# A change to a kernel

A Trainium2 kernel in raw Bass for eight cores. Each change is traced through the code before it is run; then its result is given, and at the end why.

## The inputs

From the reference program:

~~~python
kernel_name = 'mk_flamingo_gated_d4_seqx_r8_3bc8b9'
~~~

The reference program's inputs, by name, type and shape, before any split over the cores:

~~~text
x: float32 [16, 64, 512]
ctx_4096: float32 [16, 64, 512]
mask_1x1xSxS2_ff0: float32 [1, 1, 64, 64]
g_xattn: float32 [4]
g_ffn: float32 [4]
L0_xattn_Wq: float32 [512, 512]
L0_xattn_bq: float32 [512]
L0_xattn_Wk: float32 [512, 512]
L0_xattn_bk: float32 [512]
L0_xattn_Wv: float32 [512, 512]
L0_xattn_bv: float32 [512]
L0_ffn_router_w: float32 [8, 512]
L0_ffn_router_b: float32 [8]
L0_ffn_A: float32 [8, 16, 512]
L0_ffn_Bm: float32 [8, 512, 16]
L1_xattn_Wq: float32 [512, 512]
L1_xattn_Wk: float32 [512, 128]
L1_xattn_Wv: float32 [512, 128]
L1_xattn_Wo: float32 [512, 512]
L1_ffn_W: float32 [512, 512]
L1_ffn_bias: float32 [512]
L1_ffn_A: float32 [16, 16, 512]
L1_ffn_Bf: float32 [16, 512, 16]
L1_ffn_coeffs: float32 [16]
L1_ffn_scales: float32 [16]
L2_xattn_q_proj_w: float32 [4096, 512]
L2_xattn_k_proj_w: float32 [1024, 512]
L2_xattn_v_proj_w: float32 [1024, 512]
L2_xattn_o_proj_w: float32 [512, 4096]
L2_xattn_q_norm_w: float32 [128]
L2_xattn_k_norm_w: float32 [128]
L2_ffn_w_gate: float32 [1376, 512]
L2_ffn_w_up: float32 [1376, 512]
L2_ffn_w_down: float32 [512, 1376]
L3_xattn_Wq: float32 [1536, 512]
L3_xattn_Wk: float32 [384, 512]
L3_xattn_Wv: float32 [384, 512]
L3_xattn_Wo: float32 [512, 1536]
L3_ffn_w_gate_up: float32 [2752, 512]
L3_ffn_w_down: float32 [512, 1376]
~~~

## The kernel

This version passes the check below. Parts that the changes do not touch are left out, as marked.

~~~python
from contextlib import ExitStack
import numpy as np
import concourse.bass as bass
from concourse import mybir
F32 = mybir.dt.float32
F32R = mybir.dt.float32r
ALU = mybir.AluOpType
ACT = mybir.ActivationFunctionType
AX = mybir.AxisListType
CORES = 8
P = 128
B, S, D = 16, 64, 512
TOK = B * S
T = TOK // P
KC = D // P
HALF = TOK // 2
OWN_B = B // CORES
assert OWN_B * S == P and T == CORES
EPS = 1e-5
L0_H, L0_HD = 16, 32
HT = L0_H // 4
PAIRS = L0_H // 2
E_BUFS = 3
F0_E, F0_R, F0_SCALING = 8, 16, 8.0 / 16
F0_N = F0_E + P
# ... lines 26 to 28 left out
FF_CUTS = [(0, 512), (512, 512), (1024, FF - 1024)]
FF_BLOCKS = -(-FF // P)
REP = 4
L2_KV, L2_HD = 8, 128
L3_KV, L3_HD = 4, 96
L3_KVD = L3_KV * L3_HD
PIECE = 2048
# ... lines 36 to 42 stand in the diff
    gate_up = [(f"{m}{c}", i, KC * n) for c, (_, n) in enumerate(FF_CUTS) for i, m in enumerate("gu")]
    down = [(f"d{c}", 2, -(-n // P) * D) for c, (_, n) in enumerate(FF_CUTS)]
    return gate_up + down
FF_PIECES = ff_pieces()
FF_COLS = sum(n for _, _, n in FF_PIECES)
def plan_stream():
# ... lines 49 to 52 left out
    queue = pieces("l0v", "l1kv", "l2k0", "l2k1") + f2("g0", "u0", "g1", "g2") + pieces("f0", "l1q") + f2("u1", "d0", "d1")
# ... lines 54 to 58 left out
    return queue + pieces(*(f"f3{n}" for n, _, _ in FF_PIECES))
# ... lines 60 to 62 left out
def piece_size(name):
    sizes = {"l1kv": 2 * KC * P, "f0": KC * F0_N + D} | {f"l3kv{i}": KC * L3_KVD for i in range(2)}
    sizes |= {f"l3q{j}": KC * REP * L3_HD for j in range(L3_KV)} | {f"f3{n}": size for n, _, size in FF_PIECES}
    return sizes.get(name, PIECE)
CONST, CONST_COLS = {}, 0
for _n, _w in [("ident", P), ("swap", P), ("pair", P), ("ones", P), ("before", F0_E * F0_E), ("parity", 2)]:
# ... lines 69 to 78 stand in the diff
    parts = {}
    for name, shape in sizes.items():
        n = int(np.prod(shape))
        part = region[:, at:at + n]
        if len(shape) > 1:
# ... lines 84 to 88 left out
class Ring:
    def __init__(self, psum, banks, ready, drained):
        self.psum, self.banks, self.ready, self.drained = psum, banks, ready, drained
        self.at, self.n = {}, 0
    def fill(self, pe, key):
        n, depth = self.n, len(self.banks)
        self.at[key] = n
        self.n += 1
        if n >= depth:
            pe.wait_ge(self.drained[n % depth], n // depth)
        return self.psum[:, self.banks[n % depth], :]
    def filled(self, eng, key):
        n = self.at[key]
        eng.wait_ge(self.ready, n + 1)
        return self.psum[:, self.banks[n % len(self.banks)], :]
    def bank(self, key):
        return self.psum[:, self.banks[self.at[key] % len(self.banks)], :]
    def out(self, key):
        return self.drained[self.at[key] % len(self.banks)]
    def copied(self, eng, key):
        n, depth = self.at[key], len(self.banks)
        eng.wait_ge(self.drained[n % depth], n // depth + 1)
def build(nc, x_d, ctx_d, l0w_d, stream_d, f2_d, params_d, consts_d, out):
# ... lines 112 to 119 left out
    with ExitStack() as top:
        def sb(name, shape, dt=F32, scope=top):
            return scope.enter_context(nc.sbuf_tensor(name, shape, dt))
        def sem(name):
            return top.enter_context(nc.semaphore(name))
# ... lines 125 to 128 left out
        ctx_own = sb("ctx_own", [P, KC, P])
        consts = sb("consts", [P, CONST_COLS])
        params = sb("params", [P, PARAM_COLS])
# ... lines 132 to 140 left out
        er_w = sb("er_w", [P, 2])
        qk_norm = sb("qk_norm", [P, 1])
# ... lines 143 to 147 left out
        l0_mx = sb("l0_mx", [P, S])
        l0_mxb = sb("l0_mxb", [P, S])
# ... lines 150 to 160 left out
        m, _ = carve(area_ar, {"ctx_hi": (KC, TOK), "ctx_lo": (KC, TOK), "xa_hi": (KC, HALF), "xa_lo": (KC, HALF),
                               "wk_hi": (KC, D), "wk_lo": (KC, D), "wq_hi": (KC, D), "wq_lo": (KC, D)})
        ctx_hi, ctx_lo, xa_hi, xa_lo = m["ctx_hi"], m["ctx_lo"], m["xa_hi"], m["xa_lo"]
        wk_hi, wk_lo, wq_hi, wq_lo = m["wk_hi"], m["wk_lo"], m["wq_hi"], m["wq_lo"]
        m, b0 = carve(area_b, {"k": (HT, TOK), "q": (2, TOK), "e": (E_BUFS, 2, T, S), "own": (L0_H, S)})
        l0_k, l0_q, l0_e, l0_own = m["k"], m["q"], m["e"], m["own"]
        m, _ = carve(area_b, {"x": (T - 1, D)}, 14 * TOK)
        x_others = m["x"]
# ... lines 169 to 176 left out
        m, _ = carve(area_b, {"ctx": (KC, TOK), "wk": (KC, D), "wq": (KC, D)})
        ctx_in, wk_in, wq_in = m["ctx"], m["wk"], m["wq"]
# ... lines 179 to 181 left out
        l1, a1 = carve(area_a, {"k": (2, P), "vt": (P,), "v": (OWN_B, 4, 2 * L1_HD), "q": (L1_REP, P), "d": (4, 2 * L1_REP, S),
                                "pt": (4, L1_REP, P), "o": (L1_REP, P), "xa": (2, P), "y": (D,),
                                "mx": (4, 8), "sm": (4, 8), "rs": (4, 8)}, a0)
        f0, _ = carve(area_a, {"h": (P,), "logit": (F0_E,), "p": (F0_E,), "m": (1,), "beats": (F0_E, F0_E), "ties": (F0_E, F0_E),
                               "rank": (F0_E,), "w": (F0_E,), "hw": (P,), "t": (P,)}, a1)
        l0o, a1o = carve(area_a, {"v": (D,), "out": (D,)}, a1)
        assert a1o <= 12 * TOK
        l0_v, l0_out = l0o["v"], l0o["out"]
        l2, a5 = carve(area_a, {"q": (L2_KV, REP, P), "qs": (2, REP, L2_HD), "d": (2, REP, S), "pt": (2, 2, P), "o": (2, REP, P), "sq": (REP, L2_HD),
                                "ss": (L2_KV, REP), "rms": (L2_KV, REP), "rq": (L2_KV, REP), "mx": (2, REP), "sm": (2, REP), "rs": (2, REP)}, a0)
        ff, a2 = carve(area_a, {"e": (2, D), "h": (3, D), "t": (FF_BLOCKS, P)}, a0)
        m, a3 = carve(area_ar, {"hi": (FF_BLOCKS, P), "lo": (FF_BLOCKS, P), "x_hi": (KC, P), "x_lo": (KC, P)}, a2)
# ... lines 194 to 198 left out
        f2_w, f2_t = area_b, area_br
        def const(name):
            at, n = CONST[name]
            return consts[:, at:at + n]
# ... lines 203 to 209 stand in the diff
        wq_in_sem = [sem(f"wq_in{i}") for i in range(2)]
        ring_in = [sem(f"ring_in{i}") for i in range(SLOTS)]
        f2_in = [sem(f"f2_in{i}") for i in range(len(FF_PIECES))]
        wk_hi_done, wq_hi_done, ctx_hi_done = sem("wk_hi_done"), sem("wq_hi_done"), sem("ctx_hi_done")
        wk_ready, wq_ready, ctx_ready = sem("wk_ready"), sem("wq_ready"), sem("ctx_ready")
        exponent_ready, var_ready, rstd_ready, xn_ready, x_hi_done = (sem(n) for n in ("exponent_ready", "var_ready", "rstd_ready", "xn_ready", "x_hi_done"))
        tanh_ready, er_ready = sem("tanh_ready"), sem("er_ready")
        l0_first_ready, l0_m_ready, mx_ready, l0_exp, l0_added, l0_own_ready = (sem(n) for n in ("l0_first_ready", "l0_m_ready", "mx_ready", "l0_exp", "l0_added", "l0_own_ready"))
        l0_below_ready, l0_f_ready, l0_part_ready, l0_fs_ready, l0_p_ready = (sem(f"l0_{n}") for n in ("below_ready", "f_ready", "part_ready", "fs_ready", "p_ready"))
        pool_chain = sem("pool_chain")
        f0_shifted, f0_exp, f0_hw_ready = sem("f0_shifted"), sem("f0_exp"), sem("f0_hw_ready")
        v_zeroed, zeroed, zeros_read = sem("v_zeroed"), sem("zeroed"), sem("zeros_read")
        l2_k_meaned, l2_rk_ready, l2_ks_ready, qk_ready = (sem(n) for n in ("l2_k_meaned", "l2_rk_ready", "l2_ks_ready", "qk_ready"))
        l1_exp, l1_p_ready = sem("l1_exp"), sem("l1_p_ready")
        l2_squared, l2_meaned, l2_rq_ready, l2_shifted, l2_exp, l2_p_ready, l2_o_read = (sem(f"l2_{n}") for n in ("squared", "meaned", "rq_ready", "shifted", "exp", "p_ready", "o_read"))
        l3_xs_ready, l3_exp, l3_p_ready, l3_o_read = (sem(f"l3_{n}") for n in ("xs_ready", "exp", "p_ready", "o_read"))
        abs_ready, abs_row_ready, w_scaled = sem("abs_ready"), sem("abs_row_ready"), sem("w_scaled")
        rounded, f2_ready = sem("rounded"), sem("f2_ready")
        f2_x_hi, f2_h_hi, ff_d_read = sem("f2_x_hi"), sem("f2_h_hi"), sem("ff_d_read")
        dve_chain = sem("dve_chain")
        stored = sem("stored")
        gemm = Ring(psum, (0, 1), sem("gemm_ready"), [sem(f"gemm_drained{i}") for i in range(2)])
        turn = Ring(psum, (4, 5), sem("turn_ready"), [sem(f"turn_drained{i}") for i in range(2)])
        quad = Ring(psum, (2, 3, 6, 7), sem("quad_ready"), [sem(f"quad_drained{i}") for i in range(4)])
        last_read = {}
        f2_mats = [[i for i, (_, m, _) in enumerate(FF_PIECES) if m == k] for k in range(3)]
        def tile_rows(t):
            return X[:, :] if t == 0 else x_others[:, t - 1, :]
        def l0_xt(t):
# ... lines 239 to 245 stand in the diff
            n = i % SLOTS
            return ring[:, n, :] if n < RING else ring_more[:, n - RING, :]
        block = top.enter_context(nc.Block())
        @block.tensor
        def _(pe):
            ident, ones, swap, pair = (const(n) for n in ("ident", "ones", "swap", "pair"))
            def product(dst, terms, first=True, last=True):
                for n, (lhs, rhs) in enumerate(terms):
                    mm = nc.tensor.matmul(dst, lhs, rhs, start=first and n == 0, stop=last and n == len(terms) - 1)
                return mm
            def split_terms(a, b):
                return [(a[0], b[0]), (a[0], b[1]), (a[1], b[0])]
            def weights(name):
                i = piece_at[name]
                pe.wait_ge(ring_in[i % SLOTS], 16 * (i // SLOTS + 1))
                return slot(i)
            def read_by(name, ring_):
                last_read[piece_at[name]] = (ring_.ready, ring_.n)
# ... lines 264 to 267 left out
            def turn_x(i):
                for half in range(2):
# ... lines 270 to 272 left out
                    pe.wait_ge(xn_ready, T + 2 * (i - 1) + half + 1)
# ... lines 274 to 280 left out
            def l0_terms(hi, lo, w_hi, w_lo, kc, ht, half):
                w = tuple(a[:, kc, ht * P:(ht + 1) * P] for a in (w_hi, w_lo))
                x = tuple(a[:, kc, half * HALF:(half + 1) * HALF] for a in (hi, lo))
                return split_terms(w, x)
            pe.wait_ge(zeroed, 1)
            for _ in range(START_WARM):
                mm = nc.tensor.matmul(psum[:, turn.banks[0], :], xn[:, 0, 0:P], xn[:, 0, :], start=True, stop=True)
            mm.then_inc(zeros_read, 1)
            first = [(ht, half) for ht in range(2) for half in range(2)]
            dsts = [quad.fill(pe, ("l0k", *at)) for at in first]
            for kc in range(KC):
                pe.wait_ge(wk_ready, kc + 1)
                pe.wait_ge(ctx_ready, kc + 1)
                for dst, at in zip(dsts, first):
                    mm = product(dst, l0_terms(ctx_hi, ctx_lo, wk_hi, wk_lo, kc, *at), kc == 0, kc == KC - 1)
                    if kc == KC - 1:
                        mm.then_inc(quad.ready, 1)
            def l0_keys(ht, half):
                dst = gemm.fill(pe, ("l0k", ht, half))
                terms = [t for kc in range(KC) for t in l0_terms(ctx_hi, ctx_lo, wk_hi, wk_lo, kc, ht, half)]
                product(dst, terms).then_inc(gemm.ready, 1)
            def l0_turn(t):
                dst = turn.fill(pe, ("l0x", t))
                pe.wait_ge(xn_ready, t + 1)
# ... lines 305 to 321 stand in the diff
                    if t % 4 == 0:
                        (quad if ht < 2 else gemm).copied(pe, ("l0k", ht, t // 4))
                        gemm.copied(pe, ("l0q", ht, t // 4))
                    for r in range(4):
                        part = slice(32 * r, 32 * r + 32)
                        for b in range(2):
                            tok = slice(t * P + b * S, t * P + (b + 1) * S)
                            mm = nc.tensor.matmul(dst[r][b * S:(b + 1) * S, t * S:(t + 1) * S], l0_k[part, ht, tok], l0_q[part, ht % 2, tok],
# ... lines 330 to 370 stand in the diff
                p = PAIRS - 2 + r // 2
                e = l0_e[:, p % E_BUFS, r % 2, :, :].rearrange("p t q -> p (t q)")
                mm = nc.tensor.matmul(dst, pair, e, start=r == 0, stop=r == 3)
                if r == 2:
# ... lines 375 to 380 stand in the diff
                dst = ring_.fill(pe, key) if chunks[0] == 0 else ring_.bank(key)
                mm = product(dst, [(ctx_own[:, kc, :], w[:, kc * D:(kc + 1) * D]) for kc in chunks], chunks[0] == 0, chunks[-1] == KC - 1)
                if chunks[-1] == KC - 1:
                    mm.then_inc(ring_.ready, 1)
                    read_by(f"l2{m}{half}", ring_)
            def l2_swap(half):
                dst = gemm.fill(pe, ("l2vs", half))
                l2_v_ring(half).copied(pe, ("l2v", half))
                nc.tensor.matmul(dst, swap, l2_v[:, 4 * half:4 * half + 4, :].rearrange("p j d -> p (j d)"), start=True, stop=True).then_inc(gemm.ready, 1)
            def l2_turn_keys(half):
                dst = turn.fill(pe, ("l2kt", half))
                pe.wait_ge(l2_ks_ready, half + 1)
# ... lines 393 to 399 stand in the diff
                rows_h = slice(h % 4 * L0_HD, (h % 4 + 1) * L0_HD)
                pe.wait_ge(l0_p_ready, max(1, h // 4))
                for b in range(2):
                    part = slice(b * S, (b + 1) * S)
                    mm = nc.tensor.matmul(dst[b][rows_h, h // 4 * S:(h // 4 + 1) * S], l0_v[part, h * L0_HD:(h + 1) * L0_HD], l0_own[part, h, :],
# ... lines 405 to 429 stand in the diff
            w = weights("f0")
            dst = gemm.fill(pe, "f0y")
# ... lines 432 to 438 stand in the diff
            turned(2)
            for r in range(L1_REP):
                mm = product(dst[:, r * P:(r + 1) * P], [(w[:, kc * D + r * P:kc * D + (r + 1) * P], xT[:, kc, :]) for kc in range(KC)])
            mm.then_inc(gemm.ready, 1)
            read_by("l1q", gemm)
            dst = [quad.fill(pe, ("l1s", g)) for g in range(4)]
# ... lines 445 to 453 left out
            l2_rows(gemm, "v", 1)
# ... lines 455 to 477 left out
            product(dst, [(l1["o"][:, r, :], w[:, r * D:(r + 1) * D]) for r in range(L1_REP)]).then_inc(gemm.ready, 1)
# ... lines 479 to 490 left out
            product(dst, [(l1["xa"][:, c, :], w[:, KC * F1_ER + c * D:KC * F1_ER + (c + 1) * D]) for c in range(2)], first=False).then_inc(gemm.ready, 1)
# ... lines 492 to 506 left out
            def attention(layer, a, hd, groups, p_ready, o_read):
# ... lines 508 to 514 left out
                def scores(j):
# ... lines 516 to 526 left out
                for j in range(groups):
# ... lines 528 to 531 left out
                    product(dst[:, 0:n_q], [(xT[:, kc, :], w[:, kc * n_q:(kc + 1) * n_q]) for kc in range(KC)]).then_inc(quad.ready, 1)
# ... lines 533 to 575 left out
            def feed_forward(layer):
                split = layer == 2
                def matrix(name):
                    if split:
                        i, _, at, n, _ = f2_at[name]
# ... lines 581 to 586 left out
                def gate_up(c):
                    n = FF_CUTS[c][1]
                    for m in "gu":
# ... lines 590 to 592 left out
                        product(dst[:, 0:n], [(x[:, kc, :], w[:, kc * n:(kc + 1) * n]) for kc in range(KC) for x in xs]).then_inc(quad.ready, 1)
# ... lines 594 to 603 left out
                def down(c):
# ... lines 605 to 609 left out
                    last = c == len(FF_CUTS) - 1
# ... lines 611 to 643 left out
            l3_kv(0, (ctx_own, ctx_own))
# ... lines 645 to 648 left out
            for i in range(2):
                read_by(f"l3kv{i}", quad)
# ... lines 651 to 657 left out
            feed_forward(3)
        @block.sync
        def _(sp):
            for kc in range(KC):
# ... lines 662 to 676 stand in the diff
                    n = piece_size(name)
# ... lines 678 to 684 stand in the diff
                    if name == "g1":
                        sp.wait_ge(xn_ready, T)
                    if name == "u1":
                        sp.wait_ge(gemm.ready, gemm.at[("l0s", HT - 1, 3)] + 1)
                    if name == "u2":
                        sp.wait_ge(l0_p_ready, 3)
                    sp.dma_start(f2_w[:, at:at + n], f2_d[:, col:col + n]).then_inc(f2_in[i], 16)
            gemm.copied(sp, ("fy", 3))
            sp.dma_start(out, X[:, :]).then_inc(stored, 16)
            sp.wait_ge(stored, 16)
        @block.gpsimd
        def _(pool):
            nc.gpsimd.memset(minus_half[:, :], -0.5).then_inc(exponent_ready, 1)
            def rest(hi_done, ready, lo, src, hi):
                for kc in range(KC):
                    pool.wait_ge(hi_done, kc + 1)
                    nc.gpsimd.tensor_tensor(lo[:, kc, :], src[:, kc, :], hi[:, kc, :], ALU.subtract).then_inc(ready, 1)
            def root(i, at, n=1):
                pool.wait_ge(var_ready, i + 1)
                nc.gpsimd.tensor_tensor(ln_rstd[:, at:at + n], ln_ve[:, at:at + n], minus_half[:, 0:n], ALU.pow).then_inc(rstd_ready, 1)
            pool.wait_ge(exponent_ready, 1)
# ... lines 706 to 713 stand in the diff
                nonlocal adds
                adds += 1
                ins.then_inc(pool_chain, 1)
                pool.wait_ge(pool_chain, adds)
            def l0_total(ht):
# ... lines 719 to 725 left out
                link(nc.gpsimd.tensor_tensor(both, both, l0_add[:, 1, :, :], ALU.add))
                for n in (4, 2):
                    link(nc.gpsimd.tensor_tensor(both[:, 0:n, :], both[:, 0:n, :], both[:, n:2 * n, :], ALU.add))
# ... lines 729 to 735 left out
            def l2_key_norm(half):
                (gemm, quad)[half].copied(pool, ("l2k", half))
                nc.gpsimd.tensor_scalar(l2_kms[:, half, :], l2_kss[:, half, :], 1.0 / L2_HD, EPS, ALU.mult, ALU.add).then_inc(l2_k_meaned, 1)
# ... lines 739 to 742 left out
                nc.gpsimd.tensor_tensor(k, k, l2_rk[:, half, :].unsqueeze(2).to_broadcast([P, 4, L2_HD]), ALU.mult).then_inc(l2_ks_ready, 1)
# ... lines 744 to 748 left out
            for j in range(L2_KV):
                pool.wait_ge(l2_squared, j + 1)
                nc.gpsimd.tensor_scalar(l2["rms"][:, j, :], l2["ss"][:, j, :], 1.0 / L2_HD, EPS, ALU.mult, ALU.add).then_inc(l2_meaned, 1)
# ... lines 752 to 756 left out
        def _(act):
# ... lines 758 to 760 left out
            def evacuate(ring_, key, dst, src, function=ACT.Copy, **kw):
                copy(dst, src, function, **kw).then_inc(ring_.out(key), 1)
# ... lines 763 to 775 left out
            def l0_hi(t):
                src = turn.filled(act, ("l0x", t))
                if t == T // 2:
                    gemm.filled(act, ("l0k", HT - 1, 1))
                copy(l0_xt(t)[0], by_chunk(src)).then_inc(x_hi_done, 1)
            def l0_queries(ht, half):
                key = ("l0q", ht, half)
                src = gemm.filled(act, key)
                evacuate(gemm, key, l0_q[:, ht % 2, half * HALF:(half + 1) * HALF], src, ACT.Identity, bias=param("bq")[:, ht:ht + 1])
            def f2_abs(step):
                for name in F2_ABS.get(step, ()):
                    i, m, at, n, _ = f2_at[name]
# ... lines 788 to 793 left out
            def l0_first(ht):
                src = l0_score_ring(ht, 0).filled(act, ("l0s", ht, 0))
                if ht:
                    act.wait_ge(l0_m_ready, ht)
                copy(l0_acc.rearrange("p t q -> p (t q)"), src).then_inc(l0_first_ready, 1)
                l0_score_ring(ht, 3).filled(act, ("l0s", ht, 3))
                f2_abs(f"l0s{ht}")
# ... lines 801 to 807 stand in the diff
                    copy(e, e, ACT.Exp, scale=L0_HD ** -0.5).then_inc(l0_exp, 1)
            def l0_last_exps():
                ht = HT - 1
                for r in range(4):
                    l0_score_ring(ht, r).copied(act, ("l0s", ht, r))
# ... lines 813 to 837 stand in the diff
            l0_exps(0)
            l0_queries(2, 0)
# ... lines 840 to 847 stand in the diff
            evacuate(quad, "l0v", l0_v, quad.filled(act, "l0v"))
            act.wait_ge(l0_below_ready, 1)
            copy(l0_f[:, :, :], l0_f[:, :, :], ACT.Exp, scale=L0_HD ** -0.5).then_inc(l0_f_ready, 1)
            l0_last_exps()
            src = gemm.filled(act, "l1kv")
            for i in range(2):
                copy(l1["k"][:, i, :], src[:, 0:P], scale=const("parity")[:, i:i + 1])
            evacuate(gemm, "l1kv", l1["vt"], src[:, P:2 * P])
            def l2_keys(half):
                key = ("l2k", half)
                ring_ = (gemm, quad)[half]
                src = ring_.filled(act, key)
                if half:
                    gemm.copied(act, ("l2k", 0))
                for j in range(4):
                    copy(l2_sq[:, j, :], src[:, j * L2_HD:(j + 1) * L2_HD], ACT.Square, accum_out=l2_kss[:, half, j:j + 1])
                evacuate(ring_, key, l2_kr[:, half, :], src)
            def l2_rows(ring_, key, dst, half):
                evacuate(ring_, key, dst[:, 4 * half:4 * half + 4, :].rearrange("p j d -> p (j d)"), ring_.filled(act, key))
# ... lines 867 to 872 left out
            def l1_values():
# ... lines 874 to 876 left out
                for b in range(OWN_B):
                    for i in range(2):
                        part = slice(i * S, (i + 1) * S)
                        rows = (l1["vt"] if i == b else src[:, 0:P])[part, :].rearrange("p (g i d) -> p g i d", g=4, i=2)[:, :, i, :]
# ... lines 881 to 896 left out
            for g in range(4):
# ... lines 898 to 902 left out
                if g in (1, 2):
                    l2_rows(gemm, ("l2vs", g - 1), l2_vs, g - 1)
                    if g == 1:
                        act.wait_ge(qk_ready, 1)
# ... lines 907 to 913 left out
            act.wait_ge(er_ready, 1)
            copy(l1["xa"][:, 0, :], src[:, 0:P], scale=er_w[:, 0:1])
            evacuate(gemm, "f1a", l1["xa"][:, 1, :], src[:, P:2 * P], scale=er_w[:, 1:2])
            def f2_ternary(i):
                _, _, at, n, _ = f2_at[FF_PIECES[i][0]]
                act.wait_ge(rounded, i + 1)
                copy(f2_t[:, at:at + n], f2_w[:, at:at + n], bias=-MAGIC).then_inc(f2_ready, 1)
# ... lines 921 to 964 left out
            def feed_forward(layer):
# ... lines 966 to 973 left out
                def hidden(c):
                    src = turn.filled(act, ("h", layer, c))
                    dst = ff["hi"] if layer == 2 else ff["t"]
                    for rows, at, n in blocks(c):
                        first = (at - FF_CUTS[c][0] // P) * P
# ... lines 979 to 999 left out
            for half in range(2):
                src, chunks = ln_half(6, half), slice(2 * half, 2 * half + 2)
                evacuate(turn, ("ln", 6, half), xT[:, chunks, :], src)
            for half in range(2):
                src, chunks = xT[:, 2 * half:2 * half + 2, :], slice(2 * half, 2 * half + 2)
                turn.copied(act, ("ln", 6, half))
                copy(l3["xs"][:, chunks, 0:S], src[:, :, S:P])
                copy(l3["xs"][:, chunks, S:P], src[:, :, 0:S]).then_inc(l3_xs_ready, 1)
# ... lines 1008 to 1013 left out
        def _(dve):
            V = nc.vector
            steps = 0
# ... lines 1017 to 1020 left out
            def settle():
                dve.wait_ge(dve_chain, steps)
            def link(ins):
                mark(ins)
                settle()
# ... lines 1026 to 1031 left out
            def normalise(x, slot, t=0):
                V.tensor_scalar(xn[:, slot, :], x, ln_mv[:, t, 0:1], ln_rstd[:, t:t + 1], ALU.subtract, ALU.mult).then_inc(xn_ready, 1)
            def layer_norm(i):
                stats(X[:, :]).then_inc(var_ready, 1)
                inverse(T // 2 + i - 1)
                for half in range(2):
                    cols = slice(half * D // 2, (half + 1) * D // 2)
                    V.tensor_scalar(xn[:, 0, cols], X[:, cols], ln_mv[:, 0, 0:1], ln_rstd[:, 0:1], ALU.subtract, ALU.mult).then_inc(xn_ready, 1)
            def add_to_x(ring_, key, g):
                src = ring_.filled(dve, key)
                V.scalar_tensor_tensor(out=X[:, :], in0=src, scalar=g, in1=X[:, :], op0=ALU.mult, op1=ALU.add).then_inc(ring_.out(key), 1)
# ... lines 1043 to 1047 left out
            def l0_stats(t):
                if t % 4 == 0:
                    dve.wait_ge(x_in[t // 4], (2 - t // 4) * 16)
# ... lines 1051 to 1057 left out
            def l0_lo(t):
                key = ("l0x", t)
                src = turn.filled(dve, key).rearrange("p (k n) -> p k n", k=KC)
                hi, lo = l0_xt(t)
                dve.wait_ge(x_hi_done, t + 1)
                V.tensor_tensor(lo, src, hi, ALU.subtract).then_inc(turn.out(key), 1)
            def l0_keys(ht, half):
                key = ("l0k", ht, half)
                src = gemm.filled(dve, key)
                V.tensor_scalar(l0_k[:, ht, half * HALF:(half + 1) * HALF], src, param("bk")[:, ht:ht + 1], None, ALU.add).then_inc(gemm.out(key), 1)
            for t in range(4):
                l0_stats(t)
            inverse(0)
# ... lines 1071 to 1105 stand in the diff
                dve.wait_ge(l0_first_ready, ht + 1)
                for r in range(1, 4):
                    src = l0_score_ring(ht, r).filled(dve, ("l0s", ht, r)).rearrange("p (t q) -> p t q", t=T)
                    link(V.tensor_tensor(l0_acc, src, l0_acc, ALU.max))
                V.tensor_reduce(out=l0_m[:, ht, :], in_=l0_acc.rearrange("p t q -> p q t"), axis=AX.X, op=ALU.max).then_inc(l0_m_ready, 1)
                dve.wait_ge(l0_m_ready, ht + 1)
            def l0_shift(ht, m):
                for r in range(4):
                    key = ("l0s", ht, r)
# ... lines 1115 to 1117 left out
                    src = l0_score_ring(ht, r).bank(key).rearrange("p (t q) -> p t q", t=T)
                    ins = V.tensor_tensor(l0_e[:, p % E_BUFS, r % 2, :, :], src, m.unsqueeze(1).to_broadcast([P, T, S]), ALU.subtract)
                    ins.then_inc(l0_score_ring(ht, r).out(key), 1)
            for ht in range(HT - 1):
                l0_top(ht)
                l0_shift(ht, l0_m[:, ht, :])
                if ht:
                    link(V.tensor_tensor(l0_mx[:, :], l0_m[:, 0, :] if ht == 1 else l0_mx[:, :], l0_m[:, ht, :], ALU.max))
# ... lines 1126 to 1133 stand in the diff
            dve.wait_ge(l0_part_ready, HT - 1)
            V.tensor_tensor(l0_fs[:, :, :], l0_f[:, :, :], l0_part[:, :, :], ALU.mult).then_inc(l0_fs_ready, 1)
            e = l0_own[:, 0:4 * (HT - 1), :].rearrange("p (g r) q -> p g r q", r=4)
            mark(V.tensor_tensor(e, e, l0_f[:, :, :].unsqueeze(2).to_broadcast([P, HT - 1, 4, S]), ALU.mult))
            V.tensor_reduce(out=l0_red[:, :], in_=quad.filled(dve, "l0sum").rearrange("p (n q) -> p q n", n=8), axis=AX.X, op=ALU.add).then_inc(quad.out("l0sum"), 1)
            quad.copied(dve, "l0sum")
            link(V.reciprocal(l0_rs[:, :], l0_red[:, :]))
            dve.wait_ge(l0_exp, PAIRS - 2 + 4)
            last = (PAIRS - 2) % E_BUFS
            for h, n, e in ((0, 8, l0_own[:, 0:8, :]), (8, 4, l0_own[:, 8:12, :]), (12, 4, l0_e[:, last:last + 2, :, 0, :].rearrange("p b r q -> p (b r) q"))):
                V.tensor_tensor(l0_own[:, h:h + n, :], e, l0_rs[:, :].unsqueeze(1).to_broadcast([P, n, S]), ALU.mult).then_inc(l0_p_ready, 1)
            xv = X[:, :].rearrange("p (d h) -> p h d", h=L0_H)
            src = turn.filled(dve, "l0y").rearrange("p (h d) -> p h d", h=L0_H)
            V.scalar_tensor_tensor(out=xv, in0=src, scalar=tanh_g[:, 0:1], in1=xv, op0=ALU.mult, op1=ALU.add).then_inc(turn.out("l0y"), 1)
# ... lines 1148 to 1150 left out
            mark(V.tensor_tensor(f0["logit"], src[:, 0:F0_E], param("router_b"), ALU.add))
            V.tensor_copy(f0["h"], src[:, F0_E:F0_N]).then_inc(gemm.out("f0h"), 1)
# ... lines 1153 to 1169 left out
            V.tensor_tensor(f0["hw"].rearrange("p (e r) -> p e r", e=F0_E), f0["h"].rearrange("p (e r) -> p e r", e=F0_E),
                            f0["w"].unsqueeze(2).to_broadcast([P, F0_E, F0_R]), ALU.mult).then_inc(f0_hw_ready, 1)
            add_to_x(gemm, "f0y", gate[:, 0:1])
            layer_norm(2)
            def softmax_front(ring_, key, src, d, mx, n, keys):
                link(V.tensor_reduce(out=mx, in_=src, axis=AX.X, op=ALU.max))
                V.tensor_tensor(d, src, mx.unsqueeze(2).to_broadcast([P, n, keys]), ALU.subtract).then_inc(ring_.out(key), 1)
            def softmax_back(d, sm, rs, n, keys, ready):
                link(V.tensor_reduce(out=sm, in_=d, axis=AX.X, op=ALU.add))
                link(V.reciprocal(rs, sm))
                V.tensor_tensor(d, d, rs.unsqueeze(2).to_broadcast([P, n, keys]), ALU.mult).then_inc(ready, 1)
# ... lines 1181 to 1197 left out
            V.tensor_tensor(l1["y"], src, param("f1_bias"), ALU.add).then_inc(gemm.out("f1y"), 1)
# ... lines 1199 to 1203 left out
            def f2_scales():
                V.tensor_scalar(w_scale[:, :], turn.filled(dve, "abs")[:, 0:3], 1.0 / (FF * D), None, ALU.mult).then_inc(turn.out("abs"), 1)
# ... lines 1206 to 1211 left out
            def f2_round(i):
                _, m, at, n, _ = f2_at[FF_PIECES[i][0]]
# ... lines 1214 to 1216 left out
            def attention(layer, a, hd, groups, exp_done, p_ready):
                keys = S if layer == 2 else 2 * S
                def queries(j):
                    key = ("q", layer, j)
                    src = quad.filled(dve, key)[:, 0:REP * hd].rearrange("p (h d) -> p h d", h=REP)
                    if layer == 2:
                        rq = a["rq"][:, j, :]
                        dve.wait_ge(l2_rq_ready, j + 1)
                        V.tensor_tensor(a["qs"][:, j % 2, :, :], src, rq.unsqueeze(2).to_broadcast([P, REP, hd]), ALU.mult).then_inc(quad.out(key), 1)
                    else:
                        V.tensor_copy(a["qs"][:, j % 2, :, :], src).then_inc(quad.out(key), 1)
                def front(j):
# ... lines 1229 to 1231 left out
                    if layer == 2:
                        V.tensor_tensor(d, src, param("mask").unsqueeze(1).to_broadcast([P, REP, S]), ALU.add).then_inc(quad.out(key), 1)
# ... lines 1234 to 1259 left out
            def feed_forward(layer):
                by_act, other = ("u", "g") if layer == 2 else ("g", "u")
                def hidden(c):
# ... lines 1263 to 1265 left out
                    ins = V.tensor_tensor(ff["h"][:, c, 0:n], quad.filled(dve, key)[:, 0:n], ff["e"][:, c % 2, 0:n], ALU.mult)
                    ins.then_inc(quad.out(key), 1)
                def low(c):
# ... lines 1269 to 1272 left out
                    for i in range(-(-n // P)):
                        rows, blk = min(P, n - i * P), at // P + i
                        ins = V.tensor_tensor(ff["lo"][0:rows, blk, :], src[0:rows, i * P:(i + 1) * P], ff["hi"][0:rows, blk, :], ALU.subtract)
# ... lines 1276 to 1287 left out
            for half in range(2):
                key, chunks = ("ln", 5, half), slice(2 * half, 2 * half + 2)
                src = turn.filled(dve, key)[:, 0:D // 2].rearrange("p (k n) -> p k n", n=P)
                dve.wait_ge(f2_x_hi, half + 1)
                V.tensor_tensor(ff["x_lo"][:, chunks, :], src, ff["x_hi"][:, chunks, :], ALU.subtract).then_inc(turn.out(key), 1)
# ... lines 1293 to 1309 left out
    for c, (at, n) in enumerate(FF_CUTS):
# ... lines 1311 to 1313 left out
def lay_out(inputs):
# ... lines 1315 to 1346 left out
    params = np.zeros((P, PARAM_COLS), np.float32)
# ... lines 1348 to 1354 left out
        at, n = PARAM[name]
# ... lines 1356 to 1360 left out
    consts = np.zeros((P, CONST_COLS), np.float32)
    for name, a in tables.items():
        at, n = CONST[name]
# ... lines 1364 to 1371 left out
def kernel(**inputs):
# ... lines 1373 to 1376 left out
    ins = [nc.dram_tensor(n, a.shape, mybir.dt.from_np(a.dtype), kind="ExternalInput").ap() for n, a in maps[0].items()]
# ... lines 1378 to 1381 left out
~~~

## The check

Each version is built for the chip and then run in the instruction-level simulator with its race detector on. The run must end, and the outputs must be finite and agree with the reference within bounds. A version can fail by a data race, a semaphore race, a deadlock, NaN or inf, wrong values, a read of memory that it has not written, or a refusal by the build. The simulator fills memory that was never written with NaN and refuses most reads of bytes that still belong to an earlier tile.

## Change 1, to the kernel above

~~~diff
--- before.py
+++ after.py
@@ -36,7 +36,7 @@
 RING, RING_MORE = 4, 2
 SLOTS = RING + RING_MORE
 START_WARM = 4
-LN_WARM = {1: 0, 2: 1, 3: 5, 4: 4, 5: 4, 6: 3, 7: 4}
+LN_WARM = {1: 0, 2: 0, 3: 5, 4: 4, 5: 4, 6: 3, 7: 4}
 SOFTMAX_WARM = {2: (5, 1), 3: (2, 1)}
 MAGIC = 1.5 * 2.0 ** 23
 def ff_pieces():
@@ -69,10 +69,11 @@
     CONST[_n] = (CONST_COLS, _w)
     CONST_COLS += _w
 PARAM, PARAM_COLS = {}, 0
-for _n, _w in [("bv", D), ("f1_bias", D), ("mask", S), ("router_b", F0_E), ("gates", 8), ("bq", KC), ("bk", KC),
-               ("q_norm", 1), ("k_norm", 1), ("coeffs", 2), ("scales", 2)]:
+for _n, _w in [("bq", KC), ("bk", KC), ("router_b", F0_E), ("gates", 8), ("q_norm", 1), ("k_norm", 1), ("coeffs", 2), ("scales", 2),
+               ("mask", S), ("bv", D), ("f1_bias", D)]:
     PARAM[_n] = (PARAM_COLS, _w)
     PARAM_COLS += _w
+PARAM_FIRST = PARAM["mask"][0]
 def halves(layer):
     return 2 if layer == 2 else 1
 def carve(region, sizes, at=0):
@@ -203,7 +204,7 @@
         def param(name):
             at, n = PARAM[name]
             return params[:, at:at + n]
-        consts_in, params_in, own_in = sem("consts_in"), sem("params_in"), sem("own_in")
+        ident_in, consts_in, params_in, more_params_in, own_in = (sem(n) for n in ("ident_in", "consts_in", "params_in", "more_params_in", "own_in"))
         x_in = [sem(f"x_in{i}") for i in range(2)]
         ctx_in_sem = [sem(f"ctx_in{i}") for i in range(KC)]
         wk_in_sem = [sem(f"wk_in{i}") for i in range(KC)]
@@ -239,7 +240,7 @@
             hi, lo = (xa_hi, xa_lo) if t < T // 2 else (ctx_hi, ctx_lo)
             return tuple(a[:, :, t * P:(t + 1) * P] for a in (hi, lo))
         def l0_score_ring(ht, r):
-            return quad if ht < HT - 1 else (turn, turn, gemm, gemm)[r]
+            return ((quad,) * 4, (quad,) * 4, (turn, turn, quad, quad), (quad, quad, gemm, gemm))[ht][r]
         def l2_v_ring(half):
             return (quad, gemm)[half]
         def slot(i):
@@ -305,17 +306,18 @@
                 for kc in range(KC):
                     mm = nc.tensor.transpose(dst[:, kc * P:(kc + 1) * P], xn[:, t % 2, kc * P:(kc + 1) * P], ident)
                 mm.then_inc(turn.ready, 1)
-            def l0_queries(ht, half, chunks=range(KC)):
+            def l0_queries(ht, half):
                 for t in range(half * T // 2, (half + 1) * T // 2):
                     turn.copied(pe, ("l0x", t))
                 pe.wait_ge(wq_ready, KC)
-                key = ("l0q", ht, half)
-                dst = gemm.fill(pe, key) if chunks[0] == 0 else gemm.bank(key)
+                dst = gemm.fill(pe, ("l0q", ht, half))
                 hi, lo = (ctx_hi, ctx_lo) if half else (xa_hi, xa_lo)
-                terms = [t for kc in chunks for t in l0_terms(hi, lo, wq_hi, wq_lo, kc, ht, half)]
-                mm = product(dst, terms, chunks[0] == 0, chunks[-1] == KC - 1)
-                if chunks[-1] == KC - 1:
-                    mm.then_inc(gemm.ready, 1)
+                terms = [t for kc in range(KC) for t in l0_terms(hi, lo, wq_hi, wq_lo, kc, ht, half)]
+                for n, (lhs, rhs) in enumerate(terms):
+                    mm = nc.tensor.matmul(dst, lhs, rhs, start=n == 0, stop=n == len(terms) - 1)
+                    if n == len(terms) - 1:
+                        mm.then_inc(gemm.ready, 1)
+                    yield n
             def l0_scores(ht):
                 dst = [l0_score_ring(ht, r).fill(pe, ("l0s", ht, r)) for r in range(4)]
                 for t in range(T):
@@ -330,41 +332,51 @@
                                                   start=True, stop=True)
                         if t == T - 1:
                             mm.then_inc(l0_score_ring(ht, r).ready, 1)
-            pe.wait_ge(consts_in, 16)
+                    yield t
+            def steps(work, n=None):
+                for _ in range(len(range(3 * KC)) if n is None else n):
+                    next(work, None)
+            def scores_among(scores, queries, tiles):
+                for _ in range(T // tiles):
+                    steps(queries, 1)
+                    steps(scores, tiles)
+                steps(queries)
+                steps(scores)
+            l0_keys(2, 0)
+            pe.wait_ge(ident_in, 16)
             l0_turn(0)
             l0_turn(1)
-            for n, (ht, half) in enumerate([(2, 0), (2, 1), (3, 0), (3, 1)]):
-                l0_keys(ht, half)
-                l0_turn(2 + n)
-            l0_queries(0, 0)
+            l0_keys(2, 1)
+            l0_turn(2)
+            l0_keys(3, 0)
+            l0_turn(3)
+            l0_keys(3, 1)
+            l0_turn(4)
+            l0_turn(5)
+            steps(l0_queries(0, 0))
             l0_turn(6)
-            l0_queries(1, 0)
             l0_turn(7)
-            l0_queries(0, 1)
-            l0_scores(0)
-            l0_queries(1, 1)
-            l0_queries(2, 0)
-            l0_scores(1)
-            l0_queries(2, 1)
-            l0_queries(3, 0, range(0, 2))
-            l0_scores(2)
-            l0_queries(3, 0, range(2, KC))
-            l0_queries(3, 1)
-            l0_scores(3)
+            steps(l0_queries(1, 0))
+            steps(l0_queries(0, 1))
+            scores_among(l0_scores(0), l0_queries(1, 1), 1)
+            steps(l0_queries(2, 0))
+            scores_among(l0_scores(1), l0_queries(2, 1), 1)
+            steps(l0_queries(3, 0))
+            last_queries = l0_queries(3, 1)
+            steps(last_queries, 3)
+            scores_among(l0_scores(2), last_queries, 2)
+            steps(l0_scores(3))
+            pe.wait_ge(consts_in, 16)
             w = weights("l0v")
             pe.wait_ge(own_in, 16)
-            pe.wait_ge(params_in, 16)
+            pe.wait_ge(more_params_in, 16)
             dst = quad.fill(pe, "l0v")
-            product(dst, [(ctx_own[:, kc, :], w[:, kc * D:(kc + 1) * D]) for kc in range(KC)] + [(ident, param("bv"))]).then_inc(quad.ready, 1)
+            product(dst, [(ctx_own[:, kc, :], w[:, kc * D:(kc + 1) * D]) for kc in range(2)], last=False)
+            swapped = turn.fill(pe, "l0ms")
+            pe.wait_ge(mx_ready, 1)
+            nc.tensor.matmul(swapped[:, 0:S], swap, l0_mx[:, :], start=True, stop=True).then_inc(turn.ready, 1)
+            product(dst, [(ctx_own[:, kc, :], w[:, kc * D:(kc + 1) * D]) for kc in range(2, KC)] + [(ident, param("bv"))], first=False).then_inc(quad.ready, 1)
             read_by("l0v", quad)
-            dst = quad.fill(pe, "l0ms")
-            pe.wait_ge(mx_ready, 1)
-            nc.tensor.matmul(dst[:, 0:S], swap, l0_mx[:, :], start=True, stop=True).then_inc(quad.ready, 1)
-            w = weights("l1kv")
-            dst = gemm.fill(pe, "l1kv")
-            product(dst[:, 0:P], [(w[:, kc * P:(kc + 1) * P], ctx_own[:, kc, :]) for kc in range(KC)])
-            product(dst[:, P:2 * P], [(ctx_own[:, kc, :], w[:, (KC + kc) * P:(KC + kc + 1) * P]) for kc in range(KC)]).then_inc(gemm.ready, 1)
-            read_by("l1kv", gemm)
             dst = quad.fill(pe, "l0sum")
             for r in range(4):
                 pe.wait_ge(l0_exp, PAIRS - 2 + r + 1)
@@ -375,6 +387,11 @@
                     pe.wait_ge(l0_fs_ready, 1)
                     nc.tensor.matmul(dst[:, 0:(HT - 1) * S], pair, l0_fs[:, :, :].rearrange("p g q -> p (g q)"), start=False, stop=False)
             mm.then_inc(quad.ready, 1)
+            w = weights("l1kv")
+            dst = gemm.fill(pe, "l1kv")
+            product(dst[:, 0:P], [(w[:, kc * P:(kc + 1) * P], ctx_own[:, kc, :]) for kc in range(KC)])
+            product(dst[:, P:2 * P], [(ctx_own[:, kc, :], w[:, (KC + kc) * P:(KC + kc + 1) * P]) for kc in range(KC)]).then_inc(gemm.ready, 1)
+            read_by("l1kv", gemm)
             def l2_rows(ring_, m, half, chunks=range(KC)):
                 w = weights(f"l2{m}{half}")
                 key = ("l2" + m, half)
@@ -393,7 +410,6 @@
                 for j in range(4):
                     mm = nc.tensor.transpose(dst[:, j * P:(j + 1) * P], l2_kr[:, half, j * L2_HD:(j + 1) * L2_HD], ident)
                 mm.then_inc(turn.ready, 1)
-            l2_rows(gemm, "k", 0, range(0, 2))
             dst = [quad.fill(pe, ("l0o", b)) for b in range(2)]
             quad.copied(pe, "l0v")
             for h in range(L0_H):
@@ -405,25 +421,25 @@
                                           start=True, stop=True)
                     if h == L0_H - 1:
                         mm.then_inc(quad.ready, 1)
-            l2_rows(gemm, "k", 0, range(2, 3))
+            l2_rows(gemm, "k", 0, range(0, 1))
             dst = turn.fill(pe, "l0y")
             for b in range(2):
                 quad.copied(pe, ("l0o", b))
             for i in range(4):
                 mm = nc.tensor.transpose(dst[:, i * P:(i + 1) * P], l0_out[:, i * P:(i + 1) * P], ident)
             mm.then_inc(turn.ready, 1)
-            l2_rows(gemm, "k", 0, range(3, KC))
-            l2_rows(quad, "k", 1, range(0, 2))
+            l2_rows(gemm, "k", 0, range(1, KC))
             dst = gemm.fill(pe, "l1vs")
             gemm.copied(pe, "l1kv")
             nc.tensor.matmul(dst[:, 0:P], swap, l1["vt"], start=True, stop=True).then_inc(gemm.ready, 1)
+            l2_rows(quad, "k", 1, range(0, 1))
             turn_x(1)
             w = weights("f0")
             dst = gemm.fill(pe, "f0h")
             turned(1)
             product(dst[:, 0:F0_N], [(xT[:, kc, :], w[:, kc * F0_N:(kc + 1) * F0_N]) for kc in range(KC)]).then_inc(gemm.ready, 1)
-            l2_rows(quad, "k", 1, range(2, KC))
-            l2_rows(quad, "v", 0, range(0, 2))
+            l2_rows(quad, "k", 1, range(1, KC))
+            l2_rows(quad, "v", 0, range(0, 1))
             dst = turn.fill(pe, "f0t")
             pe.wait_ge(f0_hw_ready, 1)
             nc.tensor.transpose(dst[:, 0:P], f0["hw"], ident).then_inc(turn.ready, 1)
@@ -432,7 +448,7 @@
             turn.copied(pe, "f0t")
             nc.tensor.matmul(dst, f0["t"], w[:, KC * F0_N:KC * F0_N + D], start=True, stop=True).then_inc(gemm.ready, 1)
             read_by("f0", gemm)
-            l2_rows(quad, "v", 0, range(2, KC))
+            l2_rows(quad, "v", 0, range(1, KC))
             turn_x(2)
             w = weights("l1q")
             dst = gemm.fill(pe, "l1q")
@@ -662,15 +678,17 @@
                 sp.dma_start(wk_in[:, kc, :], l0w_d[0, :, kc * D:(kc + 1) * D]).then_inc(wk_in_sem[kc], 16)
                 sp.dma_start(ctx_in[:, kc, :], ctx_d[kc]).then_inc(ctx_in_sem[kc], 16)
             rows = x_d.rearrange("(t p) d -> p t d", p=P)
+            sp.dma_start(consts[:, 0:P], consts_d[:, 0:P]).then_inc(ident_in, 16)
+            sp.dma_start(params[:, 0:PARAM_FIRST], params_d[:, 0:PARAM_FIRST]).then_inc(params_in, 16)
             sp.dma_start(X[:, :], rows[:, 0, :]).then_inc(x_in[0], 16)
             sp.dma_start(x_others[:, 0:3, :], rows[:, 1:4, :]).then_inc(x_in[0], 16)
-            sp.dma_start(consts[:, :], consts_d).then_inc(consts_in, 16)
-            sp.dma_start(params[:, :], params_d).then_inc(params_in, 16)
-            sp.dma_start(x_others[:, 3:7, :], rows[:, 4:8, :]).then_inc(x_in[1], 16)
             for i in range(2):
                 cols = slice(2 * i, 2 * i + 2)
                 sp.dma_start(wq_in[:, cols, :], l0w_d[1, :, 2 * i * D:2 * (i + 1) * D].rearrange("p (k n) -> p k n", k=2)).then_inc(wq_in_sem[i], 16)
+            sp.dma_start(x_others[:, 3:7, :], rows[:, 4:8, :]).then_inc(x_in[1], 16)
             sp.dma_start(ctx_own[:, :, :], ctx_d.rearrange("k p n -> p k n")[:, :, 0:P]).then_inc(own_in, 16)
+            sp.dma_start(consts[:, P:], consts_d[:, P:]).then_inc(consts_in, 16)
+            sp.dma_start(params[:, PARAM_FIRST:], params_d[:, PARAM_FIRST:]).then_inc(more_params_in, 16)
             for kind, name in queue:
                 if kind == "ring":
                     i = piece_at[name]
@@ -678,7 +696,7 @@
                     if i >= SLOTS:
                         sp.wait_ge(*last_read[i - SLOTS])
                     elif i >= RING:
-                        sp.wait_ge(gemm.ready, gemm.at[("l0q", HT - 1, 1)] + 1)
+                        sp.wait_ge(gemm.ready, gemm.at[("l0s", HT - 1, 3)] + 1)
                     sp.dma_start(slot(i)[:, 0:n], stream_d[i, :, 0:n]).then_inc(ring_in[i % SLOTS], 16)
                 else:
                     i, _, at, n, col = f2_at[name]
@@ -706,8 +724,8 @@
             rest(wk_hi_done, wk_ready, wk_lo, wk_in, wk_hi)
             root(0, 0, 2)
             root(1, 2, 2)
+            rest(wq_hi_done, wq_ready, wq_lo, wq_in, wq_hi)
             root(2, 4, 2)
-            rest(wq_hi_done, wq_ready, wq_lo, wq_in, wq_hi)
             root(3, 6, 2)
             adds = 0
             def link(ins):
@@ -801,7 +819,7 @@
             def l0_exps(ht):
                 for p in (2 * ht, 2 * ht + 1):
                     for r in (2 * p, 2 * p + 1):
-                        quad.copied(act, ("l0s", ht, r - 4 * ht))
+                        l0_score_ring(ht, r - 4 * ht).copied(act, ("l0s", ht, r - 4 * ht))
                     e = l0_e[:, p % E_BUFS, :, :, :]
                     copy(l0_own[:, 2 * p:2 * p + 2, :], e[:, :, 0, :], ACT.Exp, scale=L0_HD ** -0.5).then_inc(l0_own_ready, 1)
                     act.wait_ge(l0_own_ready, p + 1)
@@ -813,25 +831,30 @@
                     e = l0_e[:, (2 * ht + r // 2) % E_BUFS, r % 2, :, :]
                     copy(e, e, ACT.Exp, scale=L0_HD ** -0.5).then_inc(l0_exp, 1)
             act.wait_ge(exponent_ready, 1)
+            def l0_keys(ring_, ht, half):
+                key = ("l0k", ht, half)
+                evacuate(ring_, key, l0_k[:, ht, half * HALF:(half + 1) * HALF], ring_.filled(act, key), ACT.Identity, bias=param("bk")[:, ht:ht + 1])
+            act.wait_ge(params_in, 16)
+            l0_keys(quad, 0, 0)
+            l0_keys(quad, 0, 1)
             l0_hi(0)
             l0_hi(1)
-            l0_hi(2)
-            l0_hi(3)
             for kc in range(KC):
                 act.wait_ge(wq_in_sem[kc // 2], 16)
                 copy(wq_hi[:, kc, :], wq_in[:, kc, :]).then_inc(wq_hi_done, 1)
-            act.wait_ge(params_in, 16)
+            l0_hi(2)
+            l0_keys(quad, 1, 0)
+            l0_keys(quad, 1, 1)
+            l0_hi(3)
             copy(tanh_g[:, :], param("gates"), ACT.Tanh).then_inc(tanh_ready, 1)
-            for ht in range(2):
-                for half in range(2):
-                    key = ("l0k", ht, half)
-                    evacuate(quad, key, l0_k[:, ht, half * HALF:(half + 1) * HALF], quad.filled(act, key), ACT.Identity, bias=param("bk")[:, ht:ht + 1])
+            l0_keys(gemm, 3, 0)
+            l0_keys(gemm, 3, 1)
             l0_hi(4)
             l0_hi(5)
             l0_queries(0, 0)
             l0_hi(6)
+            l0_hi(7)
             l0_queries(1, 0)
-            l0_hi(7)
             l0_queries(0, 1)
             l0_first(0)
             l0_queries(1, 1)
@@ -840,8 +863,8 @@
             l0_first(1)
             l0_queries(2, 1)
             l0_exps(1)
+            l0_queries(3, 0)
             l0_first(2)
-            l0_queries(3, 0)
             l0_queries(3, 1)
             l0_exps(2)
             l0_first(3)
@@ -1071,35 +1094,33 @@
             dve.wait_ge(zeros_read, 1)
             l0_norm(0)
             l0_norm(1)
-            dve.wait_ge(params_in, 16)
-            V.tensor_tensor(er_w[:, :], param("coeffs"), param("scales"), ALU.mult).then_inc(er_ready, 1)
-            link(V.tensor_tensor(qk_norm[:, :], param("q_norm"), param("k_norm"), ALU.mult))
-            V.tensor_scalar(qk_norm[:, :], qk_norm[:, :], L2_HD ** -0.5, None, ALU.mult).then_inc(qk_ready, 1)
             inverse(1)
             l0_norm(2)
+            l0_lo(0)
             l0_norm(3)
-            l0_lo(0)
             l0_lo(1)
+            l0_keys(2, 0)
             l0_stats(4)
             l0_stats(5)
-            l0_keys(2, 0)
             l0_lo(2)
+            l0_keys(2, 1)
             inverse(2)
             l0_norm(4)
-            l0_keys(2, 1)
             l0_lo(3)
             l0_norm(5)
             l0_stats(6)
             l0_stats(7)
-            l0_keys(3, 0)
+            l0_lo(4)
             inverse(3)
-            l0_keys(3, 1)
-            l0_lo(4)
             l0_norm(6)
             l0_lo(5)
             l0_norm(7)
             l0_lo(6)
             l0_lo(7)
+            dve.wait_ge(params_in, 16)
+            V.tensor_tensor(er_w[:, :], param("coeffs"), param("scales"), ALU.mult).then_inc(er_ready, 1)
+            link(V.tensor_tensor(qk_norm[:, :], param("q_norm"), param("k_norm"), ALU.mult))
+            V.tensor_scalar(qk_norm[:, :], qk_norm[:, :], L2_HD ** -0.5, None, ALU.mult).then_inc(qk_ready, 1)
             dve.wait_ge(tanh_ready, 1)
             mark(V.tensor_scalar(gate[:, 0:1], tanh_g[:, 4:5], F0_SCALING, None, ALU.mult))
             def l0_top(ht):
@@ -1126,8 +1147,8 @@
             l0_top(HT - 1)
             V.tensor_tensor(l0_mx[:, :], l0_mx[:, :], l0_m[:, HT - 1, :], ALU.max).then_inc(mx_ready, 1)
             dve.wait_ge(mx_ready, 1)
-            V.tensor_tensor(l0_mxb[:, :], quad.filled(dve, "l0ms")[:, 0:S], l0_mx[:, :], ALU.max).then_inc(quad.out("l0ms"), 1)
-            quad.copied(dve, "l0ms")
+            V.tensor_tensor(l0_mxb[:, :], turn.filled(dve, "l0ms")[:, 0:S], l0_mx[:, :], ALU.max).then_inc(turn.out("l0ms"), 1)
+            turn.copied(dve, "l0ms")
             V.tensor_tensor(l0_f[:, :, :], l0_m[:, 0:HT - 1, :], l0_mxb[:, :].unsqueeze(1).to_broadcast([P, HT - 1, S]), ALU.subtract).then_inc(l0_below_ready, 1)
             l0_shift(HT - 1, l0_mxb[:, :])
             dve.wait_ge(l0_f_ready, 1)
~~~

### Trace

1. Hunks in order.
   - `LN_WARM[2]` goes from 1 to 0.
   - `PARAM` is reordered. The small entries come first (4+4+8+8+1+1+2+2 = 30 columns), so `PARAM_FIRST` = 30.
   - Semaphores `ident_in` and `more_params_in` are new.
   - `l0_score_ring`: ht 0 and 1 use quad, ht 2 uses turn, turn, quad, quad, and ht 3 uses quad, quad, gemm, gemm.
   - `l0_queries` and `l0_scores` become generators, interleaved by `steps` and `scores_among`. The keys/turn order changes.
   - `l0ms` moves from quad to turn, inside the open `l0v` group. `l1kv` goes after `l0sum`. The `l2_rows` chunk splits move.
   - SP: split DMAs, new order, and ring slots 4 and 5 wait on `("l0s", 3, 3)`.
   - Pool: `rest(wq…)` goes before `root(2…)`.
   - ACT: `l0_keys` takes over (3,0) and (3,1), and the order changes. DVE: the order changes, the `params_in` wait moves late, and `l0ms` is read from turn.

2. Generators. `l0_queries` issues 3·KC = 12 matmuls, and the last one's increment comes before its `yield`. `steps` defaults to 12 `next` calls, so a fresh generator issues everything. `scores_among(…, 1)` makes 8 single query steps and 8 score steps, then up to 12 more of each. With `tiles` = 2, the queries take 3+4 steps and then the rest, while the scores take 4·2 = 8. Nothing stays unissued.

3. Ring numbers.
   - quad: first keys 0–3, scores(0) 4–7, scores(1) 8–11, scores(2) r2,r3 12,13 (banks 2,3), scores(3) r0,r1 14,15 (banks 6,7), `l0v` 16, `l0sum` 17, `l0o` 18,19, k1 20, v0 21.
   - turn: `l0x` 0–7, scores(2) r0,r1 8,9, `l0ms` 10, `l0y` 11.
   - gemm: keys (2,0),(2,1),(3,0),(3,1) 0–3; queries (0,0) 4, (1,0) 5, (0,1) 6, (1,1) 7, (2,0) 8, (2,1) 9, (3,0) 10, (3,1) 11; scores(3) r2,r3 12,13; `l1kv` 14; `l2k0` 15; `l1vs` 16.

4. Can interleaving let a `ready` count be met by a later fill of the same ring? Queries (1,1), (2,1) and (3,1) use gemm while scores 0, 1 and 2 use quad and turn. `l0v` is open on quad while `l0ms` is on turn. `l2k0` is open on gemm around `l0y` on turn. k1 is open on quad around turn and `f0h` on gemm, and v0 around `f0t` and `f0y`. No ring gets a second fill while one of its groups is open. The Trainium skill's PSUM page says `first_mm` clears only its own bank, and these groups have separate banks.

5. Startup, for a cycle. The first keys need `wk_ready` and `ctx_ready`, then `l0_keys(2,0)` needs no drain. DVE `l0_norm(0)` and `(1)` feed turns 0 and 1. ACT takes quad (0,0) and (0,1), then `l0_hi(0)` and `(1)`, so DVE `l0_lo(0)` and `(1)` drain turn to 1 each, and `l0_keys(2,0)` drains gemm bank 0. Turn 2 waits `drained[0] >= 1`: met. Keys (3,0), n=2, need DVE (2,0): met. Keys (3,1), n=3, need DVE (2,1), which follows `l0_lo(2)`. That needs ACT `l0_hi(2)`, behind only `wq_in_sem`. Pool's `rest(wq…)` needs `wq_hi_done` from before `l0_hi(2)`, so `root(2)` and `inverse(2)` follow.

6. Turns 4 and 5 need lo(2) and lo(3), both earlier on DVE. Queries (0,0), n=4, need `drained[0] >= 2`, which is ACT's (3,0), issued before `l0_hi(4)`. Turn 6 needs lo(4), and turn 7 needs lo(5). ACT's order hi(6), hi(7), q(1,0), q(0,1) matches PE. No cycle.

7. Does `l0_hi(4)` overwrite `ctx_hi` before all keys have read it? It waits `gemm.filled(act, ("l0k", HT - 1, 1))`, i.e. ready ≥ 4, and (3,1) is the last key matmul in PE order. DVE's lo(4) waits `x_hi_done` ≥ 5. Closed.

8. Does an early `l0_k` write hit live input? `k` occupies columns 0–4095 of `area_b`, the same as `ctx_in`. PE waited `ctx_ready` up to 4 before the last first-key matmul, so every subtraction of `ctx_in` has finished. `q` lies over `wk_in`, and `wk_ready` = 4 covers that. `e` from 6144 lies over `wq_in`, and queries wait `wq_ready` = KC.

9. DVE's `l0_keys(2, 0)` reads `param("bk")`, yet `dve.wait_ge(params_in, 16)` now comes much later. Is the read ordered? PE's key matmuls never wait for params, so `gemm.filled` gives nothing. But DVE's earlier `l0_lo(0)` waits `x_hi_done` ≥ 1. That increment belongs to ACT's `l0_hi(0)`, which sits after `act.wait_ge(params_in, 16)` and two key evacuations on ACT. DMA → ACT wait → `x_hi_done` → DVE is a full chain, so it closes. `bk` lies in columns 4–7, within the first DMA.

10. Late params and consts. `bv` is read by PE after `more_params_in`. The printed `mask` and `f1_bias` reads on DVE follow later PE results. `ident` is columns 0:P and is waited on. `swap`, `pair` and `parity` come after PE's `consts_in` wait, ACT's `parity` read through `l1kv`. `lay_out` places params by `PARAM[name]`. The slices 0:30 and 30: are disjoint and in bounds, fp32 aligned.

11. `l0_q` has two slots. q(2,0) and q(2,1) go to slot 0, last read by scores(0). Both query groups finish on PE after scores(0), and the TensorE page says matmuls complete in program order, so `gemm.ready` proves the reads done. q(3,0) and q(3,1) follow scores(1) likewise. scores(1) at t=4 waits q(1,1), and scores(2) at t=4 waits q(2,1), n=9.

12. Middle deadlock check. q(2,1), n=9, needs ACT q(1,1), which comes after `l0_first(0)`: met once scores(0) ends. q(3,1), n=11, needs ACT q(2,1), after `l0_first(1)`. scores(2) needs lo(6), lo(7) and shift(1) r0,r1. ACT runs `l0_exps(1)`, q(3,0), `l0_first(2)`, q(3,1). scores(3) needs shift(1) r2,r3 plus q(3,0) and q(3,1) drained. q(3,1) depends only on `l0_first(2)`, and scores(2) does not wait for it. `l0_exps` now waits on the ring that `l0_score_ring` names, which DVE increments in `l0_shift`.

13. Tail. `l0v`, n=16, needs shift(2) on scores(2) r2, and `l0ms`, n=10, needs shift(2) r0. `mx_ready` needs ACT `l0_first(3)`, issued before ACT's `l0v` evacuation. DVE then reads turn ready ≥ 11 and `copied` waits `drained[0] >= 6`: four `l0x`, one score, `l0ms` makes 6. `l0sum` waits the last exps and `l0_fs_ready`, neither of which needs `l1kv`. `l1kv`, n=14, needs shift(3) r2. `l0o` needs shift(3) r0,r1. `l0y`, n=11, needs scores(2) r1.

14. Bank collisions. ACT reads r0 in `l0_first`, and DVE touches that bank only after `l0_first_ready`. Each PE fill waits for that bank's drain. `l0x` banks are read by ACT and then DVE through `x_hi_done`.

15. `read_by("l0v", quad)` records quad.n = 17, which is right because `l0ms` left quad. Slots 4 and 5 wait for the last score, later than the last query. f0 and l1q are not needed before it, and u1 behind them waits on the same value. g1 still waits `xn_ready` T.

16. Turn's phase shifts by one (`l0y` was n=10), and quad's by one as well. The visible users address banks by key. The `LN_WARM` warm-up matmuls lie in left-out lines, and `LN_WARM[1]` = 0 shows that a zero count traces.

17. No fault found. The riskiest new access is DVE's `bk` read before its own wait, closed by `dve.wait_ge(x_hi_done, t + 1)` behind ACT's `params_in` wait. What risk remains lies in left-out lines that might assume a bank phase. The forecast is a pass.

Verdict before the run: it passes the check (chance of passing: 87 in 100).

### Result

The version passed the check. It also gave the right result on a Trainium2 chip.

## Why change 1 passed

A near version deadlocked:

~~~text
DeadlockException: Deadlock detected!
simulate(): machine quiescent with 35 timeline(s) still parked — deadlock:
  core 0 I-1748: parked on SemWait { wait: SyncWait { sync_type: semaphore, id: 196, ant_name: Some("quad_ready"), wait_mode: sem_ge_imm, wait_value: Some(17), wait_reg: None }, receive_overhead_ns: 0 }
  core 0 I-1903: parked on SemWait { wait: SyncWait { sync_type: semaphore, id: 139, ant_name: Some("var_ready"), wait_mode: sem_ge_imm, wait_value: Some(5), wait_reg: None }, receive_overhead_ns: 35 }
[cut]
~~~

From that version to this one:

~~~diff
--- before.py
+++ after.py
@@ -373,7 +373,7 @@
             dst = quad.fill(pe, "l0v")
             product(dst, [(ctx_own[:, kc, :], w[:, kc * D:(kc + 1) * D]) for kc in range(2)], last=False)
-            swapped = gemm.fill(pe, "l0ms")
+            swapped = turn.fill(pe, "l0ms")
             pe.wait_ge(mx_ready, 1)
-            nc.tensor.matmul(swapped[:, 0:S], swap, l0_mx[:, :], start=True, stop=True).then_inc(gemm.ready, 1)
+            nc.tensor.matmul(swapped[:, 0:S], swap, l0_mx[:, :], start=True, stop=True).then_inc(turn.ready, 1)
             product(dst, [(ctx_own[:, kc, :], w[:, kc * D:(kc + 1) * D]) for kc in range(2, KC)] + [(ident, param("bv"))], first=False).then_inc(quad.ready, 1)
             read_by("l0v", quad)
@@ -1148,6 +1148,6 @@
             V.tensor_tensor(l0_mx[:, :], l0_mx[:, :], l0_m[:, HT - 1, :], ALU.max).then_inc(mx_ready, 1)
             dve.wait_ge(mx_ready, 1)
-            V.tensor_tensor(l0_mxb[:, :], gemm.filled(dve, "l0ms")[:, 0:S], l0_mx[:, :], ALU.max).then_inc(gemm.out("l0ms"), 1)
-            gemm.copied(dve, "l0ms")
+            V.tensor_tensor(l0_mxb[:, :], turn.filled(dve, "l0ms")[:, 0:S], l0_mx[:, :], ALU.max).then_inc(turn.out("l0ms"), 1)
+            turn.copied(dve, "l0ms")
             V.tensor_tensor(l0_f[:, :, :], l0_m[:, 0:HT - 1, :], l0_mxb[:, :].unsqueeze(1).to_broadcast([P, HT - 1, S]), ALU.subtract).then_inc(l0_below_ready, 1)
             l0_shift(HT - 1, l0_mxb[:, :])
~~~

The tightest place is `l0ms`, filled while all four banks of `l0_scores(3)` are undrained. `l0_shift(HT - 1, l0_mxb[:, :])` drains them, and `l0_mxb` is computed from `l0ms`, so `l0ms` must not need one of those drains. `swapped = turn.fill(pe, "l0ms")` is turn fill 10. Its wait is `drained[0] >= 5`: `l0x` 0, 2, 4 and 6, plus `scores(2)` r0 at fill 8. DVE drains that last one in `l0_shift(2)`, before `l0_top(HT - 1)`. The bank is therefore free without the new maximum.

In the near version `gemm.fill(pe, "l0ms")` is gemm fill 14, after `scores(3)` r2 and r3 at 12 and 13. It waits for `drained[0] >= 7`, whose seventh increment is `l0_shift(3)` r2. That shift needs `l0_mxb`, which needs `l0ms`: a cycle.

The message fits. `l0v` is quad fill 16, so its reader waits for `quad_ready` 17, and PE closes `l0v` only after the `l0ms` matmul. I-1748 is either ACT's `l0v` evacuation or SP's `sp.wait_ge(*last_read[i - SLOTS])`, which uses the same count that `read_by("l0v", quad)` records; the printed part does not tell which. I-1903, on `var_ready` 5, is likely Pool waiting for the first later layer norm. PE's own parked wait is not in the printed part. The deciding rule comes from the code: `pe.wait_ge(self.drained[n % depth], n // depth)`.

The trace in hindsight. The forecast was right. Step 13 decided it: it gives `l0ms` as turn fill 10 and says it needs shift(2) r0, a drain that does not depend on `l0_mxb`. It also puts `l1kv` behind shift(3) r2, the very drain that the near version's `l0ms` waited for. Step 17 ranks the `bk` read as the riskiest access; its closing chain in step 9 holds, but the near run shows `l0ms` to be a place where a small edit breaks the kernel. Step 16 rested on left-out lines about bank phase, and step 10 partly on `lay_out`; the pass settles both for this version.

To carry over. When a ring fill is moved to another ring or earlier, number the fills and find who drains the bank's previous occupant; that drain must not depend on the value the new fill produces.
